# A change to a kernel

A Trainium2 kernel in raw Bass. Each change is traced through the code before it is run; then its result is given, and at the end why.

## The inputs

From the reference program:

~~~python
kernel_name = 'mk_gps_d2_gnn_r16_c71a63'
~~~

The reference program's inputs, by name, type and shape:

~~~text
x: float32 [625, 512]
src: int32 [20000]
dst: int32 [20000]
edge_weight: float32 [20000]
L0_gnn_weight: float32 [512, 512]
L0_mix_Wq: float32 [512, 512]
L0_mix_bq: float32 [512]
L0_mix_Wk: float32 [512, 512]
L0_mix_bk: float32 [512]
L0_mix_Wv: float32 [512, 512]
L0_mix_bv: float32 [512]
L0_mix_Wp: float32 [512, 512]
L0_mix_bp: float32 [512]
L0_ffn_ln1_g: float32 [512]
L0_ffn_ln1_b: float32 [512]
L0_ffn_Wq: float32 [512, 512]
L0_ffn_bq: float32 [512]
L0_ffn_Wk: float32 [512, 512]
L0_ffn_bk: float32 [512]
L0_ffn_Wv: float32 [512, 512]
L0_ffn_bv: float32 [512]
L0_ffn_Wo: float32 [512, 512]
L0_ffn_bo: float32 [512]
L0_ffn_gate_W: float32 [512, 8]
L0_ffn_gate_b: float32 [8]
L0_ffn_W1: float32 [8, 512, 2048]
L0_ffn_b1: float32 [8, 2048]
L0_ffn_W2: float32 [8, 2048, 512]
L0_ffn_b2: float32 [8, 512]
L1_gnn_Wq: float32 [2, 512, 512]
L1_gnn_bq: float32 [2, 512]
L1_gnn_Wk: float32 [2, 512, 512]
L1_gnn_Wv: float32 [2, 512, 512]
L1_gnn_Wo: float32 [2, 512, 512]
L1_gnn_bo: float32 [2, 512]
L1_gnn_W1: float32 [2, 128, 512]
L1_gnn_b1: float32 [2, 128]
L1_gnn_W2: float32 [2, 512, 128]
L1_gnn_b2: float32 [2, 512]
L1_gnn_g1: float32 [2, 512]
L1_gnn_beta1: float32 [2, 512]
L1_gnn_g2: float32 [2, 512]
L1_gnn_beta2: float32 [2, 512]
L1_gnn_ln_g: float32 [512]
L1_gnn_ln_b: float32 [512]
L1_mix_qkv_weight: float32 [1536, 512]
L1_mix_proj_weight: float32 [512, 512]
L1_mix_proj_bias: float32 [512]
L1_ffn_Wg: float32 [512, 8]
L1_ffn_W1: float32 [8, 512, 128]
L1_ffn_b1: float32 [8, 128]
L1_ffn_W2: float32 [8, 128, 512]
L1_ffn_b2: float32 [8, 512]
~~~

## The kernel

This version passes the check below. Parts that the changes do not touch are left out, as marked.

~~~python
from contextlib import ExitStack
import concourse.bass as bass
from concourse import mybir
F32 = mybir.dt.float32
BF16 = mybir.dt.bfloat16
FP16 = mybir.dt.float16
I32 = mybir.dt.int32
U32 = mybir.dt.uint32
F32R = mybir.dt.float32r
ALU = mybir.AluOpType
ACT = mybir.ActivationFunctionType
AX = mybir.AxisListType.X
N = 625
D = 512
P = 128
KC = D // P
NC = 5
NP = N // NC
EDGES = 20000
ET = EDGES // NP
GT = 6
KG = -(-ET // GT)
TP = ET + GT - 1
DW = 32
NW = -(-N // DW)
SW = N + 3
EX = 8
FF = 2048
FC = FF // P
TT = 64
MAXT = (N + EX * (TT - 1)) // TT
KT = -(-N // TT)
F1 = 128
HD = 64
PAIRS = D // (2 * HD)
ASCALE = HD ** -0.5
HALF = [(0, 312), (312, 313)]
PART = [(0, 2 * NP), (2 * NP, 3 * NP)]
WMIN = 64
SPLIT = [slice(0, 112), slice(112, NP)]
NO_EDGE = 1.0e30
EPS = 1e-5
COLS = {}
# ... lines 44 to 50 left out
NCOL = _n
ROWS = {n: i for i, n in enumerate(
    ["mix_bk", "mix_bv", "mix_bp", "ffn_bv", "ffn_bo", "ln1_g", "ln1_b", "ln_g", "ln_b", "proj_b"])}
RING = [("gnnW", "hp"), ("mixWq", "mq"), ("mixWk", "mk"), ("mixWv", "mv"), ("mixWp", "mM"), ("ffnWo", "ao"),
        ("gnnWo0", "wo0"), ("m1k", "nk"), ("m1q", "nq"), ("gnnWo1", "wo1"), ("m1v", "nv"), ("m1p", "nM")]
STAGES = {
# ... lines 57 to 64 left out
def staggered(product, turned):
    return [(product, 0), (product, 1), (product, 2), (turned, 0), (product, 3), (turned, 1), (product, 4),
            (turned, 2), (turned, 3), (turned, 4)]
ORDER = ["xnT0", "hp", "mq", "mk", "mv", "cntR", "mkv", "mks", "mM", "mz", "agg", staggered("mp", "yT"),
         6, staggered("ao", "tT"), "gate0", "rank", "xnT1", 6, "wo0", "nk", "ffa0", "ffb0", "nq", "nks", "nz",
         6, "wo1", "nv", "ffa1", "ffb1", "nkv", "nM", "gN", staggered("np", "zT"), "gate1", "h1a", "pb", "h1b", "o1"]
UNIT = []
POS = {}
SLOT = {}
OWNER = {}
COUNT = {s: k for s, (k, _) in STAGES.items()}
# ... lines 76 to 86 left out
def bank_owner(stage, i):
    n = SLOT[stage, i] - 8
    while n >= 0 and n not in OWNER:
        n -= 8
    return OWNER[n] if n >= 0 else None
def freed_count(engine, unit):
    return sum(e == engine for e in UNIT[:unit + 1])
def build(nc, ins, out):
    ctx = ExitStack()
    with ctx:
        def sem(name):
            return ctx.enter_context(nc.semaphore(name))
        def sb(name, shape, dt=F32):
            return ctx.enter_context(nc.sbuf_tensor(name, shape, dt))
        xres = sb("xres", [NP, NC, D])
        cnt_adj = sb("cnt_adj", [NP, NC, N])
        ident = sb("ident", [P, P])
# ... lines 104 to 106 left out
        onesf = sb("onesf", [P, P])
        diag = sb("diag", [P, P])
        upper = sb("upper", [NP, NP])
# ... lines 110 to 115 left out
        small = sb("small", [P, 688])
# ... lines 117 to 119 left out
        AR = EW1_SIZE + 30893
        arena = sb("arena", [P, AR])
        def at(off, p, *dims):
            n = 1
            for d in dims:
                n *= d
            v = arena[0:p, off:off + n]
            if len(dims) == 2:
                return v.rearrange("p (a b) -> p a b", b=dims[1])
            if len(dims) == 3:
                return v.rearrange("p (a b c) -> p a b c", b=dims[1], c=dims[2])
            return v
        o_ring = 8192
        o_T = o_ring + 2 * KC * D
        o_N = o_T + 3 * KC * N
        o_A = o_N + 3 * NC * D
        o_M = o_A + 8500
        ring = [at(o_ring + i * KC * D, P, KC, D) for i in range(2)]
        T1, T2, T3 = [at(o_T + i * KC * N, P, KC, N) for i in range(3)]
        N1, N2, N3 = [at(o_N + i * NC * D, NP, NC, D) for i in range(3)]
        WT = at(o_N + 2 * NC * D, NP, NC, N)
        o_D = o_N + 2 * NC * D + NC * N + 3
        assert o_D + TP * 2 * DW <= AR
        hot_dst = arena[0:NP, o_D:o_D + TP * 2 * DW].bitcast(BF16)
        hot_dst4 = hot_dst.rearrange("p (t v d) -> p t v d", v=4, d=DW)
        o_cnt = EW1_SIZE - NC * N
        cntT = at(o_cnt, NP, NC, N)
        mixv = at(0, NP, NC, D)
        assert NC * D <= o_cnt
        oa = [0]
        def take(p, *dims, dt=F32):
            n = 1
            for d in dims:
                n *= d
            w = n if dt in (F32, I32) else (n + 1) // 2
            v = arena[0:p, oa[0]:oa[0] + w]
            oa[0] += w
# ... lines 157 to 167 left out
        win_i, low_i = take(NP, ET, dt=I32), take(NP, ET, dt=I32)
        win, srcf, key = take(NP, ET), take(NP, ET), take(NP, TP)
        w_hi, w_mid, w_rest = take(NP, ET), take(NP, ET), take(NP, ET)
        low = take(NP, TP, dt=FP16)
        w_part = take(NP, 3, TP, dt=BF16)
        iota_src, iota_dst = take(NP, SW + 1, dt=FP16), take(NP, DW, dt=FP16)
# ... lines 174 to 181 left out
        w_cols = take(NW, 3)
        w_loops = take(NW, WMIN)
        n_i = take(NW, 2, dt=I32)
        bounds = take(1, WMIN, dt=I32)
# ... lines 186 to 196 left out
        PT = at(o_p, NP, 2 * NC, 2 * NP)
# ... lines 198 to 208 left out
        GN = at(o_A + 3600, NP, NC, D)
# ... lines 210 to 224 left out
        PB = take(P, 2, N)
        hb = take(P, 4, 320)
        h1T = at(o_T + KC * N, P, EX, N)
        psum = ctx.enter_context(nc.psum_tensor("psum", [P, 8 * 512], F32))
        def bank(b, p, w, off=0):
            return psum[0:p, 512 * b + off:512 * b + off + w]
        xs_dram = nc.dram_tensor("token_rows", [(MAXT + 2) * TT, D], F32, kind="Internal").ap()
        ys_dram = nc.dram_tensor("expert_rows", [MAXT * TT, D], F32, kind="Internal").ap()
        unit_full, freed_a, freed_v = sem("unit_full"), sem("freed_a"), sem("freed_v")
        ld_edges, ld_const, ld_rows = sem("ld_edges"), sem("ld_const"), sem("ld_rows")
        ld_x = sem("ld_x")
        ld_ring = [sem(f"ld_ring{i}") for i in range(2)]
        ld_ff = sem("ld_ff")
        consts = sem("consts")
        dve = sem("dve")
        ln_var, ln_sd, ln_out = sem("ln_var"), sem("ln_sd"), sem("ln_out")
        bn_var, bn_sd, bn_out = sem("bn_var"), sem("bn_sd"), sem("bn_out")
        win_ready, win_turned = sem("win_ready"), sem("win_turned")
        range_in, range_turned = sem("range_in"), sem("range_turned")
        range_cols, range_cum = sem("range_cols"), sem("range_cum")
        range_rows, range_ready = sem("range_rows"), sem("range_ready")
        dst_one, dst_parts = sem("dst_one"), sem("dst_parts")
        hot_ready, hot_free = sem("hot_ready"), sem("hot_free")
        win_full, cnt_out = sem("win_full"), sem("cnt_out")
        parts_out, part_sum, wt_out = sem("parts_out"), sem("part_sum"), sem("wt_out")
        fm_min, fm_exp = sem("fm_min"), sem("fm_exp")
        token_rows, x_biased = sem("token_rows"), sem("x_biased")
        diag_small = sem("diag_small")
        idx_ready, scale_5 = sem("idx_ready"), sem("scale_5")
        x_bp, y_bo = sem("x_bp"), sem("y_bo")
        mask_max, mask_ln, mask_out = sem("mask_max"), sem("mask_ln"), sem("mask_out")
        nbq_ready = sem("nbq_ready")
        A = []
        for a in range(3):
            A.append({n: sem(f"att{a}_{n}") for n in (
# ... lines 260 to 264 left out
        M = {n: sem(f"moe_{n}") for n in (
# ... lines 266 to 272 left out
        def full(eng, stage, i):
            eng.wait_ge(unit_full, POS[stage, i % COUNT[stage]] + 1)
        def stage_out(eng, stage, upto=None):
            e = STAGES[stage][1]
            eng.wait_ge(freed_a if e == "a" else freed_v, freed_count(e, POS[stage, (upto or COUNT[stage]) - 1]))
        def unit_bank(stage, i):
            return SLOT[stage, i] % 8
        def out_sem(stage, i):
            return freed_a if STAGES[stage][1] == "a" else freed_v
# ... lines 282 to 285 left out
        def window_ranges(engine):
            _, values = nc.values_load_multi_w_load_instructions(bounds[0:1, 0:NW], engines=[engine], min_val=1,
                                                                 max_val=NW * KG * 16384 + 64 * ET + KG)
            return values
        def tile_range(eng, packed):
            return (eng.snap((packed >> 6) & 255, min_val=0, max_val=ET - 1), eng.snap(packed & 63, min_val=1, max_val=KG),
                    eng.snap(packed >> 14, min_val=0, max_val=(NW - 1) * KG))
        @block.sync
        def _(sp):
            sp.dma_start(srci, ins["src"]).then_inc(ld_edges, 16)
            sp.dma_start(dsti, ins["dst"]).then_inc(ld_edges, 16)
            sp.dma_start(wgt, ins["edge_w"]).then_inc(ld_edges, 16)
            for p in SPLIT:
                sp.dma_start(xres[p], ins["x"][p]).then_inc(ld_x, 16)
            sp.wait_ge(ld_x, 32)
            sp.dma_start(ring[0], ins["gnnW"]).then_inc(ld_ring[0], 16)
            sp.wait_ge(ld_ring[0], 16)
            sp.dma_start(ring[1], ins["mixWq"]).then_inc(ld_ring[1], 16)
            sp.dma_start(cols[:], ins["cols"]).then_inc(ld_const, 16)
            sp.dma_start(gate_b[:], ins["gate_b"].partition_broadcast(NP)).then_inc(ld_const, 16)
            sp.dma_start(b2rows[:], ins["l1_b2"]).then_inc(ld_const, 16)
            sp.dma_start(gateW[:, 0:KC * EX], ins["gateW"]).then_inc(ld_const, 16)
            sp.dma_start(gateW1[:, 0:KC * EX], ins["gateW1"]).then_inc(ld_const, 16)
            def ring_load(n):
                full(sp, RING[n - 2][1], -1)
                sp.dma_start(ring[n % 2], ins[RING[n][0]]).then_inc(ld_ring[n % 2], 16)
            def attention_loads(a, name, between=lambda: None):
                s = A[a]
                def load(i):
                    if i:
                        sp.wait_ge(s["proj"], 6 * (i - 1) + 4)
                    sp.dma_start(aw[:, 0:1], ins[name][i][:, 0:1]).then_inc(s["wq"], 16)
                    sp.dma_start(aw[:, 1:2], ins[name][i][:, 1:2]).then_inc(s["wk"], 16)
                    if i:
                        sp.wait_ge(s["proj"], 6 * (i - 1) + 6)
                    sp.dma_start(aw[:, 2:3], ins[name][i][:, 2:3]).then_inc(s["wv"], 16)
                load(0)
                between()
                for i in range(1, PAIRS):
                    load(i)
            ring_load(2)
            sp.wait_ge(win_full, NW)
            for p in SPLIT:
                sp.dma_start(rows[p], ins["rows"].partition_broadcast(p.stop - p.start)).then_inc(ld_rows, 16)
            ring_load(3)
            ring_load(4)
            full(sp, "mkv", -1)
            sp.dma_start(EW1[0], ins["moeW1"][0]).then_inc(M["first0"], 16)
            def att0_between():
                ring_load(5)
            attention_loads(0, "att0", att0_between)
            def first_weights(buf, expert):
                sp.dma_start(EW1[buf], ins["moeW1"][expert]).then_inc(M[f"first{buf}"], 16)
            def second_weights(buf, expert):
                sp.dma_start(EW2[buf], ins["moeW2"][expert]).then_inc(M[f"second{buf}"], 16)
                for q in range(2):
                    sp.dma_start(eb2[buf][q * TT:(q + 1) * TT, :],
                                 ins["moe_b2"][expert, q * (D // 2):(q + 1) * (D // 2)].partition_broadcast(TT)
                                 ).then_inc(M[f"second{buf}"], 16)
# ... lines 345 to 361 left out
            def ff_loads(l):
                sp.dma_start(ffW1[:], ins[f"ffW1_{l}"]).then_inc(ld_ff, 16)
                sp.dma_start(ffW2[:], ins[f"ffW2_{l}"]).then_inc(ld_ff, 16)
            def later_loads():
                for n in range(6, 8):
                    ring_load(n)
                ff_loads(0)
                sp.dma_start(l1W1, ins["l1W1"]).then_inc(l1w, 16)
                sp.dma_start(l1W2, ins["l1W2"]).then_inc(l1w, 16)
            attention_loads(1, "att1", later_loads)
            def later_loads_2():
                for n in range(8, 11):
                    ring_load(n)
                full(sp, "ffb0", -1)
                ff_loads(1)
# ... lines 377 to 379 left out
            for c in range(NC):
                sp.wait_ge(x_done, c + 1)
                for p in SPLIT:
                    sp.dma_start(out[p, c, :], xres[p, c, :]).then_inc(stored, 16)
            sp.wait_ge(stored, 32 * NC)
        @block.gpsimd
        def _(pool):
            def head_blocks(hd, ready, n):
                blocks = lambda t: t[:].rearrange("p (b d) -> p b d", d=hd)
                pool.affine_select(out=blocks(diag), in_=blocks(onesf), compare_op=ALU.is_gt, fill=0.0, base=1,
                                   pattern=[[-hd, P // hd], [0, hd]], channel_multiplier=1).then_inc(ready, 1)
                pool.wait_ge(ready, n)
                pool.affine_select(out=blocks(diag), in_=blocks(diag), compare_op=ALU.is_gt, fill=0.0, base=hd,
                                   pattern=[[hd, P // hd], [0, hd]], channel_multiplier=-1).then_inc(ready, 1)
# ... lines 394 to 475 left out
            for n, name in enumerate(["ln_b", "proj_b"]):
                for c in range(NC):
                    if n:
                        pool.wait_ge(x_biased, c + 1)
                    pool.tensor_tensor(xres[:, c, :], xres[:, c, :], row(name), ALU.add).then_inc(x_biased, 1)
        @block.tensor
        def _(pe):
            def take_bank(stage, i):
                n = bank_owner(stage, i)
                if n is not None:
                    e = UNIT[n]
                    pe.wait_ge(freed_a if e == "a" else freed_v, freed_count(e, n))
                return unit_bank(stage, i)
            def turn_chunk(stage, src, c):
                b = take_bank(stage, c)
                for k in range(KC):
                    mm = pe.transpose(bank(b, P, NP, NP * k), src[:, c, k * P:(k + 1) * P], ident[0:NP, 0:NP])
                mm.then_inc(unit_full, 1)
            def rows_to_cols(stage, src, ready):
                for c in range(NC):
                    ready(c)
                    turn_chunk(stage, src, c)
            def ring_ready(n):
                pe.wait_ge(ld_ring[n % 2], 16 * (n // 2 + 1))
            def product_chunk(stage, srcT, w, c):
                b = take_bank(stage, c)
                for k in range(KC):
                    mm = pe.matmul(bank(b, NP, D), srcT[:, k, c * NP:(c + 1) * NP], w[:, k, :],
                                   start=(k == 0), stop=(k == KC - 1))
                mm.then_inc(unit_full, 1)
            def product_rows(stage, srcT, n):
                ring_ready(n)
                for c in range(NC):
                    product_chunk(stage, srcT, ring[n % 2], c)
            def product_cols(stage, srcT, n, also=lambda b: None):
                ring_ready(n)
                for m in range(KC):
                    for h, (o, w) in enumerate(HALF):
                        b = take_bank(stage, 2 * m + h)
                        also(b)
                        for k in range(KC):
                            mm = pe.matmul(bank(b, P, w), ring[n % 2][:, k, m * P:(m + 1) * P],
                                           srcT[:, k, o:o + w], start=(k == 0), stop=(k == KC - 1))
                        mm.then_inc(unit_full, 1)
            pe.wait_ge(consts, 16)
            pe.wait_ge(win_ready, 1)
            for s in range(2):
                mm = pe.transpose(bank(7, ET // 2, NP, NP * s), win[:, s * (ET // 2):(s + 1) * (ET // 2)],
                                  ident[0:NP, 0:NP])
            mm.then_inc(win_turned, 1)
            pe.wait_ge(range_in, 1)
            for s in range(2):
                mm = pe.transpose(bank(6, NW, ET // 2, (ET // 2) * s), t_in[:, s, :], ident[0:ET // 2, 0:ET // 2])
            mm.then_inc(range_turned, 1)
            pe.wait_ge(range_cols, 1)
            pe.matmul(bank(5, NW, WMIN), upper[0:NW, 0:NW], w_loops, start=True, stop=True).then_inc(range_cum, 1)
            rows_to_cols("xnT0", N1, lambda c: pe.wait_ge(ln_out, c + 1))
            stage_out(pe, "xnT0")
            pe.wait_ge(range_cols, 2)
            pe.matmul(bank(4, 1, WMIN), w_cols[:, 2:3], ident[0:NW, 0:WMIN],
                      start=True, stop=True).then_inc(range_rows, 1)
            product_rows("hp", T1, 0)
            pe.wait_ge(range_ready, 1)
            ranges = window_ranges(mybir.EngineType.PE)
            def window_banks(w):
                return 512 * (2 * (w % 4))
            pe.wait_ge(dst_one, 1)
            pe.wait_ge(dst_parts, 3)
            stage_out(pe, "hp")
            for w in range(NW):
                first, k, before = tile_range(pe, ranges[w])
                o = window_banks(w)
                if w >= 4:
                    pe.wait_ge(parts_out, w - 3)
                for q in range(2):
                    mm = pe.matmul(psum[:, o + 512 * q:o + 512 * q + WMIN], zero_bf[:, :], iota_src[:, 0:WMIN],
                                   start=True, stop=False, skip_group_check=True)
                if w == 0:
                    mm.then_inc(hot_free, GT)
                with pe.Fori(0, k) as j:
# ... lines 556 to 568 left out
            def window_out(b):
                w = NW - 4 + b // 2
                pe.wait_ge(parts_out, w + 1)
            product_cols("mq", T1, 1, window_out)
            product_rows("mk", T1, 2)
            product_rows("mv", T1, 3)
            pe.wait_ge(cnt_out, NW)
            for c in range(NC):
                b = take_bank("cntR", 2 * c)
# ... lines 578 to 582 left out
            def key_values(stage, kr, vr):
                b = take_bank(stage, 0)
                for m in range(KC):
                    for c in range(NC):
                        mm = pe.matmul(bank(b, P, P, P * m), vr[:, c, m * P:(m + 1) * P], kr[:, c, m * P:(m + 1) * P],
                                       start=(c == 0), stop=(c == NC - 1))
                mm.then_inc(unit_full, 1)
            def key_sums(stage, kr):
                b = take_bank(stage, 0)
                for m in range(KC):
                    for c in range(NC):
                        mm = pe.matmul(bank(b, P, P, P * m), kr[:, c, m * P:(m + 1) * P], onesf[0:NP, :],
                                       start=(c == 0), stop=(c == NC - 1))
                mm.then_inc(unit_full, 1)
            def denominators(stage, qT):
                for m in range(KC):
                    for h, (o, w) in enumerate(HALF):
                        b = take_bank(stage, 2 * m + h)
                        pe.matmul(bank(b, P, w), k_blocks[:, m, :], qT[:, m, o:o + w],
                                  start=True, stop=True).then_inc(unit_full, 1)
            def folded_weights(stage, n):
                ring_ready(n)
                for m in range(KC):
                    b = take_bank(stage, m)
                    pe.matmul(bank(b, P, D), kv_blocks[:, m, :], ring[n % 2][:, m, :],
                              start=True, stop=True).then_inc(unit_full, 1)
            stage_out(pe, "mk")
            stage_out(pe, "mv")
# ... lines 611 to 616 left out
            denominators("mz", T2)
            pe.wait_ge(wt_out, NW)
            for c in range(NC):
                b = take_bank("agg", c)
# ... lines 621 to 626 left out
            def turned_when_normal(stage, src, n, c):
                pe.wait_ge(ln_out, n * NC + c + 1)
                turn_chunk(stage, src, c)
# ... lines 630 to 696 left out
                def context(u):
                    i, c = divmod(u, NC)
                    pe.wait_ge(s["pTc"], 3 * u + 3)
                    if c == 0:
                        pe.wait_ge(s["vc"], 2 * i + 2)
                    for j in range(NC):
                        for h in range(2):
                            mm = pe.matmul(psum[h * HD:(h + 1) * HD, 5 * 512 + 256:5 * 512 + 256 + NP],
                                           vv[i % 2][:, j, h * HD:(h + 1) * HD],
                                           PT[:, u % 2 * NC + j, h * NP:(h + 1) * NP],
                                           start=(j == 0), stop=(j == NC - 1))
                    mm.then_inc(s["av"], 1)
# ... lines 709 to 730 left out
            def early_ao(c, ctx):
                if c == 0:
                    ring_ready(5)
                pe.wait_ge(ctx, (PAIRS - 1) * NC + c + 1)
                product_chunk("ao", T2, ring[5 % 2], c)
# ... lines 736 to 739 left out
            def gate_chunk(b, srcT, W, c):
                for k in range(KC):
                    mm = pe.matmul(bank(b, NP, WMIN, WMIN * c), srcT[:, k, c * NP:(c + 1) * NP],
                                   W[:, k * EX:k * EX + WMIN], start=(k == 0), stop=(k == KC - 1))
                return mm
# ... lines 745 to 766 left out
            def tile_columns(n):
                pe.wait_ge(M["xs"], n * 16 + 16)
                pe.matmul(bank(5, P, TT), xs[:, 0:P], ident[0:TT, 0:TT], start=True, stop=True)
                for k4 in range(1, KC):
                    mm = pe.transpose(bank(5, P, TT, TT * k4), xs[:, k4 * P:(k4 + 1) * P], ident[0:TT, 0:TT])
                mm.then_inc(M["xsT"], 1)
# ... lines 773 to 811 left out
                def out_unit(n):
                    m, (o, w) = n % KC, PART[n // KC]
                    b = take_bank(f"wo{l}", n)
                    for k in range(KC):
                        mm = pe.matmul(bank(b, P, w), ring[(6 + 3 * l) % 2][:, k, m * P:(m + 1) * P], T3[:, k, o:o + w],
                                       start=(k == 0), stop=(k == KC - 1))
                    mm.then_inc(unit_full, 1)
                def early_out(n, ctx):
                    if n == 0:
                        ring_ready(6 + 3 * l)
                        pe.wait_ge(ctx, (PAIRS - 1) * NC + 2)
                    out_unit(n)
# ... lines 824 to 878 left out
            def hidden(stage, first):
                for n in range(COUNT[stage]):
                    f, h = divmod(first + n, 2)
                    o, w = HALF[h]
                    b = take_bank(stage, n)
                    for k in range(KC):
                        mm = pe.matmul(bank(b, P, w), l1W1[:, k, f * P:(f + 1) * P], T1[:, k, o:o + w],
                                       start=(k == 0), stop=(k == KC - 1))
                    mm.then_inc(unit_full, 1)
# ... lines 888 to 897 left out
            for c in range(NC):
                b = take_bank("o1", c)
                for f in range(EX):
# ... lines 901 to 904 left out
                    pe.matmul(bank(b, NP, D), h1T[:, f, c * NP:(c + 1) * NP], l1W2[:, f, :], start=(f == 0), stop=False)
                pe.matmul(bank(b, NP, D), twos[:], b2rows[:], start=False, stop=True).then_inc(unit_full, 1)
        @block.scalar
        def _(act):
            def chunk_view(b):
                return bank(b, P, KC * NP).rearrange("p (k n) -> p k n", k=KC)
            def cols_out(stage, dst):
                for c in range(NC):
                    full(act, stage, c)
                    act.activation(dst[:, :, c * NP:(c + 1) * NP], chunk_view(unit_bank(stage, c)),
                                   ACT.Copy).then_inc(freed_a, 1)
            def rows_out(stage, dst, func=ACT.Copy):
                for c in range(NC):
                    full(act, stage, c)
                    act.activation(dst[:, c, :], bank(unit_bank(stage, c), NP, D), func).then_inc(freed_a, 1)
            def deviation(n):
                act.wait_ge(ln_var, NC * (n + 1))
                act.activation(small[0:NP, 40:45], small[0:NP, 30:35], ACT.Sqrt).then_inc(ln_sd, NC)
            def chunk_deviation(n, c):
                act.wait_ge(ln_var, NC * n + c + 1)
                act.activation(small[0:NP, 40 + c:41 + c], small[0:NP, 30 + c:31 + c], ACT.Sqrt).then_inc(ln_sd, 1)
            def chunk_cols_out(stage, dst, c):
                full(act, stage, c)
                act.activation(dst[:, :, c * NP:(c + 1) * NP], chunk_view(unit_bank(stage, c)),
                               ACT.Copy).then_inc(freed_a, 1)
            deviation(0)
            cols_out("xnT0", T1)
            rows_out("hp", N2)
            for w in range(NW):
                act.wait_ge(win_full, w + 1)
                o, n = 512 * (2 * (w % 4)), min(DW, N - DW * w)
                sums = psum[0:NP, o:o + NC * P].rearrange("p (c x) -> p c x", x=P)
                act.activation(cntT[:, :, DW * w:DW * w + n], sums[:, :, 3 * DW:3 * DW + n], ACT.Copy).then_inc(cnt_out, 1)
                if w >= 2:
                    act.wait_ge(wt_out, w - 1)
                act.activation(parts[w % 2], sums[:, :, 0:3 * DW], ACT.Copy).then_inc(parts_out, 1)
            def feature_exps(units):
                for n in units:
                    act.wait_ge(fm_min, n + 1)
                    p, w = (P, HALF[n % 2][1]) if n < 8 else (NP, D)
                    act.activation(fm[0:p, 1, 0:w], fm[0:p, 0, 0:w], ACT.Exp).then_inc(fm_exp, 1)
# ... lines 946 to 950 left out
            act.wait_ge(M["st"], 16)
            def folded_out(stage, dst):
                for m in range(KC):
                    full(act, stage, m)
                    act.activation(dst[:, m, :], bank(unit_bank(stage, m), P, D), ACT.Copy).then_inc(freed_a, 1)
            act.wait_ge(wt_out, NW)
            folded_out("mM", Mw[0])
            for c in range(NC):
# ... lines 959 to 962 left out
            def attention(a, bk):
                s = A[a]
                def projected(i, n):
                    act.wait_ge(s["proj"], 6 * i + n + 1)
                    o, w = HALF[n // 2]
                    src = bank(6 + n % 2, P, w)
                    if n in (0, 3):
                        act.activation(qt[i % 2][:, o:o + w], src, ACT.Identity, bias=nbq[:, i + a * KC:i + a * KC + 1],
                                       scale=-ASCALE).then_inc(s["qk"], 1)
                    elif bk:
                        act.activation(kt[i % 2][:, o:o + w], src, ACT.Identity, bias=col(bk, i)).then_inc(s["qk"], 1)
                    else:
                        act.activation(kt[i % 2][:, o:o + w], src, ACT.Copy).then_inc(s["qk"], 1)
                def exponentials(u):
                    for h in range(2):
                        act.wait_ge(s["max"], 2 * u + h + 1)
                        n = 2 * (u % 3) + h
                        act.activation(Sx[u % 3][h], Sx[u % 3][h], ACT.Exp, bias=small[0:NP, 80 + n:81 + n], scale=-1.0,
                                       accum_out=small[0:NP, 120 + n:121 + n]).then_inc(s["exp"], 1)
                def turned_out(u):
                    if u >= 2:
                        act.wait_ge(s["av"], u - 1)
                    for h in range(2):
                        act.wait_ge(s["pT"], 3 * u + h + 1)
                        act.activation(PT[:, u % 2 * NC:u % 2 * NC + 4, h * NP:(h + 1) * NP],
                                       bank(3 + h, NP, 4 * NP).rearrange("p (j n) -> p j n", j=4),
                                       ACT.Copy).then_inc(s["pTc"], 1)
                    act.wait_ge(s["pT"], 3 * u + 3)
                    act.activation(PT[:, u % 2 * NC + 4, :], bank(5, NP, 2 * NP), ACT.Copy).then_inc(s["pTc"], 1)
                act.activation(small[0:1, 95 + a:96 + a], onesf[0:1, 0:1], ACT.Exp)
                for n in range(4):
# ... lines 994 to 1009 left out
            def token_cols(c):
                full(act, "tT", c)
                for k in range(KC):
                    i_ = act.activation(T3[:, k, c * NP:(c + 1) * NP], bank(unit_bank("tT", c), P, NP, NP * k),
                                        ACT.Identity, bias=col("ln1_b", k), scale=col("ln1_g", k))
                i_.then_inc(freed_a, 1)
# ... lines 1016 to 1043 left out
            def batch_deviation(n):
                act.wait_ge(bn_var, n + 1)
                act.activation(small[:, 40:44], small[:, 30:34], ACT.Sqrt).then_inc(bn_sd, 1)
# ... lines 1047 to 1071 left out
            def scaled_rows(c):
                act.wait_ge(scale_5, c + 1)
                act.activation(N1[:, c, :], xres[:, c, :], ACT.Identity, bias=small[0:NP, 65 + c:66 + c],
                               scale=small[0:NP, 60 + c:61 + c]).then_inc(ln_out, 1)
# ... lines 1076 to 1086 left out
            for w in range(2):
                for h, (o, n) in enumerate([(0, 4 * NP), (4 * NP, NP)]):
                    full(act, "pb", 2 * w + h)
                    act.activation(PB[:, w, o:o + n], bank(unit_bank("pb", 2 * w + h), P, n), ACT.Copy).then_inc(freed_a, 1)
            for n in range(16):
                f, h = divmod(n, 2)
# ... lines 1093 to 1097 left out
        def _(ve):
            done = [0]
            def link(ins_):
                done[0] += 1
                ins_.then_inc(dve, 1)
                ve.wait_ge(dve, done[0])
            def chunk_stats(src, c):
                return ve.bn_stats(small[0:NP, 6 * c:6 * c + 6], src[:, c, :])
            def norm_moments():
                for c in range(NC):
                    i_ = ve.bn_aggr(small[0:NP, 50 + 2 * c:52 + 2 * c], small[0:NP, 6 * c:6 * c + 6])
                link(i_)
                mv = small[0:NP, 50:60].rearrange("p (c t) -> p c t", t=2)
                ve.tensor_scalar(small[0:NP, 30:35], mv[:, :, 1], EPS, None, ALU.add).then_inc(ln_var, NC)
            def norm_scales(n):
                ve.wait_ge(ln_sd, NC * (n + 1))
                link(ve.reciprocal(small[0:NP, 60:65], small[0:NP, 40:45]))
            def chunk_moments(src, c):
                mv = small[0:NP, 50 + 2 * c:52 + 2 * c]
                link(chunk_stats(src, c))
                link(ve.bn_aggr(mv, small[0:NP, 6 * c:6 * c + 6]))
                ve.tensor_scalar(small[0:NP, 30 + c:31 + c], mv[:, 1:2], EPS, None, ALU.add).then_inc(ln_var, 1)
            def chunk_normal(n, src, dst, c):
                rstd = small[0:NP, 60 + c:61 + c]
                ve.wait_ge(ln_sd, NC * n + c + 1)
                link(ve.reciprocal(rstd, small[0:NP, 40 + c:41 + c]))
                ve.tensor_scalar(dst[:, c, :], src[:, c, :], small[0:NP, 50 + 2 * c:51 + 2 * c], rstd,
                                 ALU.subtract, ALU.mult).then_inc(ln_out, 1)
            def norm_apply(n, src, dst):
                mv = small[0:NP, 50:60].rearrange("p (c t) -> p c t", t=2)
                norm_scales(n)
                for c in range(NC):
                    i_ = ve.tensor_scalar(dst[:, c, :], src[:, c, :], mv[:, c, 0:1], small[0:NP, 60 + c:61 + c],
                                          ALU.subtract, ALU.mult)
                    i_.then_inc(ln_out, 1)
            def layer_norm(n, src, dst):
                norm_moments()
                norm_apply(n, src, dst)
            ve.wait_ge(ld_edges, 48)
            ve.tensor_scalar(low_i, dsti, DW - 1, None, ALU.bitwise_and)
            ve.tensor_copy(srcf, srci)
            ve.tensor_scalar(w_hi.bitcast(I32), wgt.bitcast(I32), -65536, None, ALU.bitwise_and)
            ve.memset(key[:, ET:TP], -1.0)
            ve.memset(low[:, ET:TP], 0.0)
            ve.memset(w_part[:, :, ET:TP], 0.0)
            link(ve.tensor_scalar(win_i, dsti, DW.bit_length() - 1, None, ALU.logical_shift_right))
            ve.tensor_copy(win, win_i).then_inc(win_ready, 1)
            ve.wait_ge(win_ready, 1)
            ve.tensor_copy(low[:, 0:ET], low_i)
            ve.tensor_copy(w_part[:, 0, 0:ET], w_hi)
            ve.scalar_tensor_tensor(key[:, 0:ET], win, 1024.0, srcf, ALU.mult, ALU.add)
            link(ve.tensor_tensor(w_rest, wgt, w_hi, ALU.subtract))
            link(ve.tensor_scalar(w_mid.bitcast(I32), w_rest.bitcast(I32), -65536, None, ALU.bitwise_and))
            ve.tensor_copy(w_part[:, 1, 0:ET], w_mid)
            ve.tensor_tensor(w_part[:, 2, 0:ET], w_rest, w_mid, ALU.subtract)
            ve.wait_ge(consts, 16)
            ve.wait_ge(win_turned, 1)
            turned = bank(7, ET // 2, 2 * NP).rearrange("p (s n) -> p s n", s=2)
            ve.tensor_reduce(t_lo, turned, AX, ALU.min)
            link(ve.tensor_reduce(t_hi, turned, AX, ALU.max))
            for s in range(2):
                i_ = ve.tensor_scalar(t_in[:, s, :], iota_w, t_lo[:, s:s + 1], None, ALU.is_ge)
            link(i_)
            for s in range(2):
                i_ = ve.scalar_tensor_tensor(t_in[:, s, :], iota_w, t_hi[:, s:s + 1], t_in[:, s, :], ALU.is_le, ALU.mult)
            i_.then_inc(range_in, 1)
            ve.wait_ge(ld_x, 32)
            for c in range(NC):
                i_ = chunk_stats(xres, c)
            link(i_)
            norm_moments()
            ve.wait_ge(range_turned, 1)
            for v in range(2):
                link(ve.tensor_tensor(w_scan, bank(6, NW, ET), iota_t[:, v, :], ALU.mult))
                link(ve.tensor_reduce(w_end[:, v:v + 1], w_scan, AX, ALU.max))
            link(ve.tensor_scalar(w_end[:, 2:3], w_end[:, 1:2], -1.0, float(ET), ALU.mult, ALU.add))
            link(ve.tensor_scalar(w_cols[:, 0:1], w_end[:, 2:3], float(ET - 1), None, ALU.min))
            link(ve.tensor_tensor(w_end[:, 3:4], w_end[:, 0:1], w_cols[:, 0:1], ALU.subtract))
            link(ve.tensor_scalar(w_end[:, 4:5], w_end[:, 3:4], 1.0, float(GT - 1), ALU.max, ALU.add))
            link(ve.tensor_scalar(n_i[:, 0:1], w_end[:, 4:5], float(65536 // GT + 1), None, ALU.mult))
            link(ve.tensor_scalar(n_i[:, 1:2], n_i[:, 0:1], 16, None, ALU.logical_shift_right))
            ve.tensor_copy(w_loops, n_i[:, 1:2].to_broadcast([NW, WMIN])).then_inc(range_cols, 1)
            ve.scalar_tensor_tensor(w_cols[:, 1:2], w_cols[:, 0:1], 64.0, n_i[:, 1:2], ALU.mult,
                                    ALU.add)
            norm_apply(0, xres, N1)
            ve.wait_ge(range_cum, 1)
            ve.scalar_tensor_tensor(w_cols[:, 2:3], bank(5, NW, 1), 16384.0, w_cols[:, 1:2], ALU.mult,
                                    ALU.add).then_inc(range_cols, 1)
            ve.tensor_tensor(hot_dst4[:, :, 3, :], low.unsqueeze(2).to_broadcast([NP, TP, DW]),
                             iota_dst.unsqueeze(1).to_broadcast([NP, TP, DW]), ALU.is_equal).then_inc(dst_one, 1)
            ve.wait_ge(range_rows, 1)
            ve.tensor_copy(bounds, bank(4, 1, WMIN)).then_inc(range_ready, 1)
            ve.wait_ge(dst_one, 1)
            for v in range(3):
                ve.tensor_tensor(hot_dst4[:, :, v, :], hot_dst4[:, :, 3, :],
                                 w_part[:, v, :].unsqueeze(2).to_broadcast([NP, TP, DW]), ALU.mult).then_inc(dst_parts, 1)
            ve.wait_ge(range_ready, 1)
            ranges = window_ranges(mybir.EngineType.DVE)
            for w in range(NW):
                first, k, before = tile_range(ve, ranges[w])
                with ve.Fori(0, k) as j:
                    for s in range(GT):
                        e = nc.s_assert_within(first + j * GT + s, 0, TP - 1,
                                               skip_runtime_bounds_check_because="a window's tiles end below TP")
                        ve.wait_ge(hot_free, (before + j) * GT + s + 1)
                        ve.tensor_scalar(one_src[:, s, :], iota_src[:, 0:SW], float(1024 * w), key[:, bass.ds(e, 1)],
                                         ALU.add, ALU.is_equal).then_inc(hot_ready, 1)
            ve.wait_ge(ld_const, 16 * 5)
            for n in range(8):
# ... lines 1207 to 1228 left out
            def mask_count(c):
                full(ve, "cntR", 2 * c + 1)
                o = 512 * unit_bank("cntR", 2 * c) + 12
                ve.tensor_scalar(lnc[c % 2], psum[0:NP, o:o + N], 1.0, None, ALU.max).then_inc(mask_max, 1)
                ve.tensor_scalar(cnt_adj[:, c, :], psum[0:NP, o:o + N], 0.5, NO_EDGE, ALU.is_lt,
                                 ALU.mult).then_inc(freed_v, 2)
            mask_count(0)
            for c in range(NC):
# ... lines 1237 to 1239 left out
                ve.wait_ge(freed_v, freed_count("v", POS["cntR", 2 * c + 1]))
                ve.tensor_tensor(cnt_adj[:, c, :], cnt_adj[:, c, :], lnc[c % 2], ALU.subtract).then_inc(mask_out, 1)
                ve.wait_ge(mask_out, c + 1)
            def diagonal_blocks(stage, dst):
                full(ve, stage, 0)
                ve.tensor_tensor(dst, bank(unit_bank(stage, 0), P, KC * P).rearrange("p (m n) -> p m n", m=KC),
                                 diag[:].unsqueeze(1).to_broadcast([P, KC, P]), ALU.mult).then_inc(freed_v, 1)
            def add_normal(stage, base, ready, n, total, dst):
                for c in range(NC):
                    full(ve, stage, c)
                    ve.wait_ge(ready, c + 1)
                    ve.tensor_tensor(total[:, c, :], bank(unit_bank(stage, c), NP, D), base[:, c, :],
                                     ALU.add).then_inc(freed_v, 1)
                    ve.wait_ge(freed_v, freed_count("v", POS[stage, c]))
                    chunk_moments(total, c)
                    if c:
                        chunk_normal(n, total, dst, c - 1)
                chunk_normal(n, total, dst, NC - 1)
            diagonal_blocks("mkv", kv_blocks)
            diagonal_blocks("mks", k_blocks)
            for n in range(8):
# ... lines 1261 to 1264 left out
                link(ve.reciprocal(z, bank(unit_bank("mz", n), P, w)))
                ve.tensor_tensor(T2[:, m, o:o + w], T2[:, m, o:o + w], z, ALU.mult).then_inc(freed_v, 1)
            for c in range(NC):
                full(ve, "agg", c)
# ... lines 1269 to 1279 left out
                def values(i, n):
                    ve.wait_ge(s["proj"], 6 * i + n + 1)
                    c, w = (0, 3) if n == 4 else (3, 2)
                    src_ = bank(6 + n % 2, NP, P * w).rearrange("p (c d) -> p c d", d=P)
                    if bv:
                        b_ = rows[:, ROWS[bv], i * P:(i + 1) * P].unsqueeze(1).to_broadcast([NP, w, P])
                        ve.tensor_tensor(vv[i % 2][:, c:c + w, :], src_, b_, ALU.add).then_inc(s["vc"], 1)
                    else:
                        ve.tensor_copy(vv[i % 2][:, c:c + w, :], src_).then_inc(s["vc"], 1)
                def largest(u):
                    ve.wait_ge(s["score"], u + 1)
                    if u >= 3:
                        ve.wait_ge(s["pT"], 3 * (u - 2))
                    for h, o in ((0, 0), (1, 1536 - N)):
                        n = 2 * (u % 3) + h
                        mask = cnt_adj[:, u % NC, :] if a else zero_col.to_broadcast([NP, N])
                        ve.tensor_tensor_reduce(Sx[u % 3][h], psum[0:NP, o:o + N], mask, 1.0, NO_EDGE / 10, ALU.add,
                                                ALU.min, small[0:NP, 80 + n:81 + n]).then_inc(s["max"], 1)
                def scaled(u):
                    n = 2 * (u % 3)
                    total, inv = small[0:NP, 120 + n:122 + n], small[0:NP, 140 + n:142 + n]
                    ve.wait_ge(s["exp"], 2 * u + 2)
                    ve.tensor_scalar(total, total, 1.0e-16, None, ALU.add).then_inc(s["sum"], 1)
                    ve.wait_ge(s["sum"], 2 * u + 1)
                    ve.reciprocal(inv, total).then_inc(s["sum"], 1)
                    ve.wait_ge(s["sum"], 2 * u + 2)
                    for h in range(2):
                        ve.tensor_scalar(Sx[u % 3][h], Sx[u % 3][h], inv[:, h:h + 1], None,
                                         ALU.mult).then_inc(s["prob"], 1)
                def context_out(u):
                    i, c = divmod(u, NC)
                    ve.wait_ge(s["av"], u + 1)
                    ve.tensor_copy(dst[:, i, c * NP:(c + 1) * NP],
                                   psum[:, 5 * 512 + 256:5 * 512 + 256 + NP]).then_inc(s["ctx"], 1)
# ... lines 1314 to 1399 left out
            def tile_columns(n):
                ve.wait_ge(M["xsT"], n + 1)
                ve.tensor_copy(xsT.rearrange("p a b -> p (a b)"), bank(5, P, KC * TT)).then_inc(M["xsTv"], 1)
# ... lines 1403 to 1445 left out
            def add_cols(stage, base, bias, parts, also=lambda n: None):
                for n in range(8):
                    if parts is PART:
                        m, (o, w) = n % KC, PART[n // KC]
                    else:
                        m, (o, w) = n // 2, HALF[n % 2]
                    full(ve, stage, n)
                    ve.scalar_tensor_tensor(T2[:, m, o:o + w], bank(unit_bank(stage, n), P, w), col(bias, m),
                                            base[:, m, o:o + w], ALU.add, ALU.add).then_inc(freed_v, 1)
                    also(n)
                ve.wait_ge(freed_v, freed_count("v", POS[stage, 7]))
            def divide_queries(n):
                m, (o, w) = n // 2, HALF[n % 2]
                stage_out(ve, "nz", n + 1)
                link(ve.reciprocal(Zs[:, m, o:o + w], Zs[:, m, o:o + w]))
                i_ = ve.tensor_tensor(Q2[:, m, o:o + w], Q2[:, m, o:o + w], Zs[:, m, o:o + w], ALU.mult)
                if n == 7:
                    link(i_)
# ... lines 1464 to 1490 left out
            def row_scales(c):
                rstd = small[0:NP, 60 + c:61 + c]
                ve.wait_ge(ln_sd, NC * 5 + c + 1)
                link(ve.reciprocal(rstd, small[0:NP, 40 + c:41 + c]))
                ve.scalar_tensor_tensor(small[0:NP, 65 + c:66 + c], small[0:NP, 50 + 2 * c:51 + 2 * c], -1.0, rstd,
                                        ALU.mult, ALU.mult).then_inc(scale_5, 1)
# ... lines 1497 to 1532 left out
def kernel(**inputs):
# ... lines 1534 to 1537 left out
    def as_rows(x):
        return x.reshape(NC, NP, D).transpose(1, 0, 2)
    def edges(x):
        return x.reshape(ET, NP).T
    def weight(w):
        return w.reshape(w.shape[0] // P, P, w.shape[1]).transpose(1, 0, 2)
    def pair_weights(q, k, v):
        w = np.stack([q, k, v]).reshape(3, KC, P, PAIRS, P)
        return w.transpose(3, 2, 0, 1, 4)
# ... lines 1547 to 1577 left out
    ins = {k[3:]: nc.dram_tensor(k, v.shape, mybir.dt.from_np(v.dtype), kind="ExternalInput").ap()
           for k, v in arrays.items()}
    out = nc.dram_tensor("out_rows", [NP, NC, D], F32, kind="ExternalOutput").ap()
# ... lines 1581 to 1584 left out
~~~

## The check

Each version is built for the chip and then run in the instruction-level simulator with its race detector on. The run must end, and the outputs must be finite and agree with the reference within bounds. A version can fail by a data race, a semaphore race, a deadlock, NaN or inf, wrong values, a read of memory that it has not written, or a refusal by the build. The simulator fills memory that was never written with NaN and refuses most reads of bytes that still belong to an earlier tile. The race detector takes semaphore waits and drains, with what follows from them, as order. Queue order serves between TensorE's matmuls and transposes, except in the row-tile case below; on another engine it does not order a compute instruction's write after an earlier compute instruction's read, whatever the distance. It also counts as data races, when nothing orders them, two engines on one PSUM bank and 32-partition quadrant, reads included; two matmuls from different row tiles of one tiling mode into one bank and quadrant; and two Pool instructions in which different Q7 cores both read or both write the same 16 partitions, the cores being counted from each operand's start partition. A wait on an engine's compute instruction covers its earlier compute instructions. Most reads of SBUF or PSUM bytes last written under another tensor's name are refused, padding included.

## Change 1, to the kernel above

~~~diff
--- before.py
+++ after.py
@@ -141,6 +141,7 @@
         o_D = o_N + 2 * NC * D + NC * N + 3
         assert o_D + TP * 2 * DW <= AR
         hot_dst = arena[0:NP, o_D:o_D + TP * 2 * DW].bitcast(BF16)
+        tile_halves = [slice(0, TP // 2), slice(TP // 2, TP)]
         hot_dst4 = hot_dst.rearrange("p (t v d) -> p t v d", v=4, d=DW)
         o_cnt = EW1_SIZE - NC * N
         cntT = at(o_cnt, NP, NC, N)
@@ -244,6 +245,8 @@
         range_cols, range_cum = sem("range_cols"), sem("range_cum")
         range_rows, range_ready = sem("range_rows"), sem("range_ready")
         dst_one, dst_parts = sem("dst_one"), sem("dst_parts")
+        edge_low, edge_parts, wide_low, wide_parts = (
+            sem("edge_low"), sem("edge_parts"), sem("wide_low"), sem("wide_parts"))
         hot_ready, hot_free = sem("hot_ready"), sem("hot_free")
         win_full, cnt_out = sem("win_full"), sem("cnt_out")
         parts_out, part_sum, wt_out = sem("parts_out"), sem("part_sum"), sem("wt_out")
@@ -295,8 +298,6 @@
             sp.dma_start(srci, ins["src"]).then_inc(ld_edges, 16)
             sp.dma_start(dsti, ins["dst"]).then_inc(ld_edges, 16)
             sp.dma_start(wgt, ins["edge_w"]).then_inc(ld_edges, 16)
-            for p in SPLIT:
-                sp.dma_start(xres[p], ins["x"][p]).then_inc(ld_x, 16)
             sp.wait_ge(ld_x, 32)
             sp.dma_start(ring[0], ins["gnnW"]).then_inc(ld_ring[0], 16)
             sp.wait_ge(ld_ring[0], 16)
@@ -527,20 +528,24 @@
             for s in range(2):
                 mm = pe.transpose(bank(6, NW, ET // 2, (ET // 2) * s), t_in[:, s, :], ident[0:ET // 2, 0:ET // 2])
             mm.then_inc(range_turned, 1)
-            pe.wait_ge(range_cols, 1)
-            pe.matmul(bank(5, NW, WMIN), upper[0:NW, 0:NW], w_loops, start=True, stop=True).then_inc(range_cum, 1)
             rows_to_cols("xnT0", N1, lambda c: pe.wait_ge(ln_out, c + 1))
             stage_out(pe, "xnT0")
+            ring_ready(0)
+            product_chunk("hp", T1, ring[0], 0)
+            pe.wait_ge(range_cols, 1)
+            pe.matmul(bank(2, NW, WMIN), upper[0:NW, 0:NW], w_loops, start=True, stop=True).then_inc(range_cum, 1)
+            product_chunk("hp", T1, ring[0], 1)
             pe.wait_ge(range_cols, 2)
-            pe.matmul(bank(4, 1, WMIN), w_cols[:, 2:3], ident[0:NW, 0:WMIN],
+            pe.matmul(bank(3, 1, WMIN), w_cols[:, 2:3], ident[0:NW, 0:WMIN],
                       start=True, stop=True).then_inc(range_rows, 1)
-            product_rows("hp", T1, 0)
+            for c in range(2, NC):
+                product_chunk("hp", T1, ring[0], c)
             pe.wait_ge(range_ready, 1)
             ranges = window_ranges(mybir.EngineType.PE)
             def window_banks(w):
                 return 512 * (2 * (w % 4))
-            pe.wait_ge(dst_one, 1)
-            pe.wait_ge(dst_parts, 3)
+            pe.wait_ge(dst_one, 2)
+            pe.wait_ge(dst_parts, 6)
             stage_out(pe, "hp")
             for w in range(NW):
                 first, k, before = tile_range(pe, ranges[w])
@@ -927,8 +932,24 @@
                 full(act, stage, c)
                 act.activation(dst[:, :, c * NP:(c + 1) * NP], chunk_view(unit_bank(stage, c)),
                                ACT.Copy).then_inc(freed_a, 1)
+            for p in SPLIT:
+                act.dma_start(xres[p], ins["x"][p]).then_inc(ld_x, 16)
+            act.wait_ge(consts, 2)
+            act.activation(small[0:1, 94:95], onesf[0:1, 0:1], ACT.Sqrt)
+            def widened(dst, src, t, ready):
+                n = t.stop - t.start
+                act.activation(dst[:, t, :], src[:, t].unsqueeze(2).to_broadcast([NP, n, DW]), ACT.Copy).then_inc(ready, 1)
+            act.wait_ge(edge_low, 1)
+            for t in tile_halves:
+                widened(hot_dst4[:, :, 3, :], low, t, wide_low)
+            act.wait_ge(edge_parts, 3)
+            widened(hot_dst4[:, :, 0, :], w_part[:, 0, :], tile_halves[0], wide_parts)
             deviation(0)
+            widened(hot_dst4[:, :, 0, :], w_part[:, 0, :], tile_halves[1], wide_parts)
             cols_out("xnT0", T1)
+            for v in (1, 2):
+                for t in tile_halves:
+                    widened(hot_dst4[:, :, v, :], w_part[:, v, :], t, wide_parts)
             rows_out("hp", N2)
             for w in range(NW):
                 act.wait_ge(win_full, w + 1)
@@ -1143,13 +1164,13 @@
             link(ve.tensor_scalar(win_i, dsti, DW.bit_length() - 1, None, ALU.logical_shift_right))
             ve.tensor_copy(win, win_i).then_inc(win_ready, 1)
             ve.wait_ge(win_ready, 1)
-            ve.tensor_copy(low[:, 0:ET], low_i)
-            ve.tensor_copy(w_part[:, 0, 0:ET], w_hi)
+            ve.tensor_copy(low[:, 0:ET], low_i).then_inc(edge_low, 1)
+            ve.tensor_copy(w_part[:, 0, 0:ET], w_hi).then_inc(edge_parts, 1)
             ve.scalar_tensor_tensor(key[:, 0:ET], win, 1024.0, srcf, ALU.mult, ALU.add)
             link(ve.tensor_tensor(w_rest, wgt, w_hi, ALU.subtract))
             link(ve.tensor_scalar(w_mid.bitcast(I32), w_rest.bitcast(I32), -65536, None, ALU.bitwise_and))
-            ve.tensor_copy(w_part[:, 1, 0:ET], w_mid)
-            ve.tensor_tensor(w_part[:, 2, 0:ET], w_rest, w_mid, ALU.subtract)
+            ve.tensor_copy(w_part[:, 1, 0:ET], w_mid).then_inc(edge_parts, 1)
+            ve.tensor_tensor(w_part[:, 2, 0:ET], w_rest, w_mid, ALU.subtract).then_inc(edge_parts, 1)
             ve.wait_ge(consts, 16)
             ve.wait_ge(win_turned, 1)
             turned = bank(7, ET // 2, 2 * NP).rearrange("p (s n) -> p s n", s=2)
@@ -1166,6 +1187,7 @@
                 i_ = chunk_stats(xres, c)
             link(i_)
             norm_moments()
+            norm_apply(0, xres, N1)
             ve.wait_ge(range_turned, 1)
             for v in range(2):
                 link(ve.tensor_tensor(w_scan, bank(6, NW, ET), iota_t[:, v, :], ALU.mult))
@@ -1177,20 +1199,24 @@
             link(ve.tensor_scalar(n_i[:, 0:1], w_end[:, 4:5], float(65536 // GT + 1), None, ALU.mult))
             link(ve.tensor_scalar(n_i[:, 1:2], n_i[:, 0:1], 16, None, ALU.logical_shift_right))
             ve.tensor_copy(w_loops, n_i[:, 1:2].to_broadcast([NW, WMIN])).then_inc(range_cols, 1)
-            ve.scalar_tensor_tensor(w_cols[:, 1:2], w_cols[:, 0:1], 64.0, n_i[:, 1:2], ALU.mult,
-                                    ALU.add)
-            norm_apply(0, xres, N1)
+            link(ve.scalar_tensor_tensor(w_cols[:, 1:2], w_cols[:, 0:1], 64.0, n_i[:, 1:2], ALU.mult,
+                                         ALU.add))
             ve.wait_ge(range_cum, 1)
-            ve.scalar_tensor_tensor(w_cols[:, 2:3], bank(5, NW, 1), 16384.0, w_cols[:, 1:2], ALU.mult,
+            ve.scalar_tensor_tensor(w_cols[:, 2:3], bank(2, NW, 1), 16384.0, w_cols[:, 1:2], ALU.mult,
                                     ALU.add).then_inc(range_cols, 1)
-            ve.tensor_tensor(hot_dst4[:, :, 3, :], low.unsqueeze(2).to_broadcast([NP, TP, DW]),
-                             iota_dst.unsqueeze(1).to_broadcast([NP, TP, DW]), ALU.is_equal).then_inc(dst_one, 1)
             ve.wait_ge(range_rows, 1)
-            ve.tensor_copy(bounds, bank(4, 1, WMIN)).then_inc(range_ready, 1)
-            ve.wait_ge(dst_one, 1)
+            ve.tensor_copy(bounds, bank(3, 1, WMIN)).then_inc(range_ready, 1)
+            for h, t in enumerate(tile_halves):
+                ve.wait_ge(wide_low, h + 1)
+                ve.tensor_tensor(hot_dst4[:, t, 3, :], hot_dst4[:, t, 3, :],
+                                 iota_dst.unsqueeze(1).to_broadcast([NP, t.stop - t.start, DW]),
+                                 ALU.is_equal).then_inc(dst_one, 1)
+            ve.wait_ge(dst_one, 2)
             for v in range(3):
-                ve.tensor_tensor(hot_dst4[:, :, v, :], hot_dst4[:, :, 3, :],
-                                 w_part[:, v, :].unsqueeze(2).to_broadcast([NP, TP, DW]), ALU.mult).then_inc(dst_parts, 1)
+                for h, t in enumerate(tile_halves):
+                    ve.wait_ge(wide_parts, 2 * v + h + 1)
+                    ve.tensor_tensor(hot_dst4[:, t, v, :], hot_dst4[:, t, v, :], hot_dst4[:, t, 3, :],
+                                     ALU.mult).then_inc(dst_parts, 1)
             ve.wait_ge(range_ready, 1)
             ranges = window_ranges(mybir.EngineType.DVE)
             for w in range(NW):
~~~

### Trace

1. The hunks in order.
 - `tile_halves`: slices 0..82 and 82..165 of TP = 160 + 6 - 1 = 165.
 - Four new semaphores: `edge_low`, `edge_parts`, `wide_low`, `wide_parts`.
 - SP: the two `xres` loads leave the queue; `sp.wait_ge(ld_x, 32)` stays.
 - PE: the range matmuls move from banks 5 and 4 to banks 2 and 3, placed between `hp` chunks; the waits become `dst_one` 2 and `dst_parts` 6.
 - ACT: the `xres` loads, a Sqrt into `small[0:1, 94:95]`, and eight broadcast copies into `hot_dst4`.
 - DVE, edges: increments on `low` and on the three `w_part` writes.
 - DVE: `norm_apply(0, ...)` moves ahead of `range_turned`; `w_cols[:, 1:2]` gains a link; banks 2 and 3 are read; `hot_dst4` is now computed in place, in halves.

2. Slices and addresses. TP // 2 = 82, so the halves hold 82 and 83 tiles and cover 165. o_T = 8192 + 4096 = 12288, o_N = 19788, and o_D = 19788 + 5120 + 3125 + 3 = 28036. The region takes 165 * 64 = 10560 words and ends at 38596. N1 ends at 22348, N2 at 24908, WT at 28033. `hot_dst` is therefore disjoint from T1, N1, N2 and WT. Can ACT's much earlier write hit a live temporary? The `take` cursor starts at 0, and the printed edge arrays use a few thousand words. Lines inside `take` are left out, but nothing printed moves the cursor to 28036.

3. The `xres` load. ACT issues both DMAs before any wait, each adding 16 to `ld_x`. SP and DVE wait for 32, the full total, so no partial count is consumed. The Trainium skill's DMA page allows plain DMAs from the ACT queue. SP issues all three edge loads before its own `ld_x` wait, so neither queue blocks the other's start.

4. The table preload. `act.wait_ge(consts, 2)` precedes a read of `onesf[0:1, 0:1]`. Is `onesf` written by count 2? Pool's constant lines are left out; the printed `head_blocks` only reads `onesf`. This cannot be settled from the printed lines. The destination, column 94, meets none of these printed columns of `small`: 0..69, 80..85, 95 + a, 120.., 140..

5. ACT's sources. The pad columns of `low` and `w_part` are memset by DVE before `link(... win_i ...)`. `low[:, 0:ET]` carries `edge_low` 1, and the three parts raise `edge_parts` to 3 in DVE order. ACT waits for 1 and then for 3, which covers data and pads. Could these bytes be overwritten while ACT still reads? The EW1 load waits for `mkv`, which PE computes after the window loop, which follows `dst_parts` 6, which DVE reaches only after `wide_parts` 6. ACT's own cntT writes require `win_full`, beyond the same chain.

6. The copies. Halves of index 3 raise `wide_low` to 1 and 2. v0h0, v0h1, v1h0, v1h1, v2h0, v2h1 raise `wide_parts` from 1 to 6. DVE waits for 2 * v + h + 1: first trip 1, v=1 h=0 gives 3, last trip 6. All match the issue order. Values of `low` are 0..31, exact in BF16, and the parts already are BF16, so Copy through FP32 keeps them. The source is a stride-0 innermost read and both sides lie in SBUF.

7. The in-place DVE steps. `hot_dst4[:, t, 3, :]` is compared with `iota_dst`, element onto the same element; BF16 and FP16 inputs are converted by element. `ve.wait_ge(dst_one, 2)` orders both halves before they are read as a multiplicand. Meanwhile ACT writes indices 0..2. These are separate 64-byte runs from index 3, so no byte is shared. The product per element is w_part times one-hot, as before. PE waits for `dst_one` 2 and `dst_parts` 6, the totals of 2 and 3 * 2.

8. PSUM banks. `xnT0` has five units, banks 0..4, and `hp` then takes 5, 6, 7, 0, 1. The window_out mapping agrees: `mq` starts at bank 2, owned by w = 17 there. `hp` chunk 0 enters bank 5 with no owner, and bank 5 no longer carries range data. Chunk 1 enters bank 6, where DVE reads the turned ranges twice. Does a wait cover that? Yes: `pe.wait_ge(range_cols, 1)` stands before chunk 1, and that increment follows the linked `w_scan` reads. Chunk 2 enters bank 7, whose DVE reads precede `range_in`, already waited for. Chunks 3 and 4 take banks 0 and 1, freed by `stage_out(pe, "xnT0")`.

9. Banks 2 and 3. ACT's reads of `xnT0` chunks 2 and 3 end before either range matmul, by the same `stage_out`. DVE reads bank 2 after `range_cum` 1 and raises `range_cols` to 2. It reads bank 3 after `range_rows` 1 and raises `range_ready`. PE reuses banks 2 and 3 at w = 1, after `pe.wait_ge(range_ready, 1)`, which covers both reads. The Trainium skill's PSUM page makes a collision a matter of bank and quadrant; no two engines meet here.

10. DVE reorder. `norm_moments()` raises `ln_var` to 5, ACT's `deviation(0)` raises `ln_sd` to 5, and `norm_apply` starts with that wait and links the reciprocal. The old `norm_apply` also separated the `w_cols[:, 1:2]` write from its read through its link. The new `link(...)` supplies that order directly, needed because DVE's pipeline drain does not make same-engine read-after-write safe.

11. Deadlock walk. ACT waits for `edge_low` and `edge_parts`, both posted by DVE before any wait on ACT's compute. DVE then needs `win_turned` (PE), `ld_x` (ACT, already issued) and `ln_sd` (ACT after v0h0, no later dependency). PE posts `range_turned` before waiting for `ln_out`. DVE posts `ln_out` 5, then `range_cols` 1. PE finishes `xnT0` with ACT's cols_out, runs `hp` 0, consumes `range_cols` 1 and posts `range_cum`. DVE posts `range_cols` 2, PE posts `range_rows`, DVE posts `range_ready`. ACT's last four copies wait for nothing, and `rows_out("hp")` follows them. Chunks 3 and 4 need only `xnT0` freed. No cycle exists.

12. Semaphore ownership. Each new semaphore has one incrementing engine and one direction of wait. Four more stay plausible under the 256 on the core, of which some are reserved; the exact total rests on left-out lists.

13. Weighing. No printed line yields a fault. The riskiest new access is the in-place use of `hot_dst4`, closed by `ve.wait_ge(wide_parts, 2 * v + h + 1)`. Next comes bank 6 under `hp` chunk 1, closed by `pe.wait_ge(range_cols, 1)`. The residue is whether `consts` 2 covers `onesf`; otherwise the forecast is a pass.

Verdict before the run: it passes the check (chance of passing: 83 in 100).

### Result

The version passed the check. It also gave the right result on a Trainium2 chip.

## Why change 1 passed

A near version failed with a data race:

~~~text
RaceCondition: Single-core race (core 0)
READ(arena) without proper synchronization with prior op WRITE(arena) which is DVE instruction #50, but this READ is only synchronized with DVE instructions through #49.
Prior Instruction I-8755 : DVE TensorScalarPtr out=[dt.float32@arena_set+4928:[[39085, 20], [1, 1]]] in=[dt.float32@arena_set+4927:[[39085, 20], [1, 1]], 64, dt.int32@arena_set+4995:[[39085, 20], [1, 1]]] op0=AluOpType.mult reverse0=False op1=AluOpType.add reverse1=False apply_transpose=False is_tensor_scalar_addr=False is_scalar_tensor_tensor=True is_tensor_tensor_scan=False negate_second_output=False 
[cut]
~~~

From that version to this one:

~~~diff
--- before.py
+++ after.py
@@ -1200,6 +1200,6 @@
             link(ve.tensor_scalar(n_i[:, 1:2], n_i[:, 0:1], 16, None, ALU.logical_shift_right))
             ve.tensor_copy(w_loops, n_i[:, 1:2].to_broadcast([NW, WMIN])).then_inc(range_cols, 1)
-            ve.scalar_tensor_tensor(w_cols[:, 1:2], w_cols[:, 0:1], 64.0, n_i[:, 1:2], ALU.mult,
-                                    ALU.add)
+            link(ve.scalar_tensor_tensor(w_cols[:, 1:2], w_cols[:, 0:1], 64.0, n_i[:, 1:2], ALU.mult,
+                                         ALU.add))
             ve.wait_ge(range_cum, 1)
             ve.scalar_tensor_tensor(w_cols[:, 2:3], bank(2, NW, 1), 16384.0, w_cols[:, 1:2], ALU.mult,
~~~

The place most easily broken is the read of `w_cols[:, 1:2]` by the DVE instruction that forms `w_cols[:, 2:3]`. Before the change, `norm_apply(0, xres, N1)` stood between write and read, and the `link` on its reciprocal made DVE wait past the write. The change moves `norm_apply` ahead of `ve.wait_ge(range_turned, 1)`, so that order is lost. The remaining `ve.wait_ge(range_cum, 1)` does not supply it: PE raises `range_cum` after `range_cols` 1, which is posted by the `w_loops` copy, one instruction before the write.

The new `link(ve.scalar_tensor_tensor(w_cols[:, 1:2], ...))` increments `dve` on the write and waits for it. The near version differs only in lacking it. Its message names the write at arena column 4928 with multiplier 64 as DVE #50, with the read synchronised through #49. The reader is cut from the message; the only printed read of that column is the next `scalar_tensor_tensor`. Counting the printed DVE instructions puts the `w_loops` copy at #49 and the write at #50.

The deciding rule, from the message and the Trainium skill's VectorE page, is that DVE issue order and its DRAIN do not make a same-engine read after write safe. The new handoffs between DVE and ACT, in both directions, hold too: `edge_low`, `edge_parts`, `wide_low` and `wide_parts` are each waited for before the bytes are used.

The trace in hindsight. Step 10 decided it: it saw that the old `norm_apply` link separated the write of `w_cols[:, 1:2]` from its read, and that the new `link(...)` replaces it. Steps 8 and 9 close the bank moves, with `range_cols` 1 before `hp` chunk 1 in bank 6. The recounted addresses, 28036 to 38596, and the six `wide_parts` counts hold. Step 4 left open whether `consts` 2 covers `onesf`; the pass settles this for the simulator's check. Steps 2, 8 and 12 leaned partly on left-out lines: the body of `take`, the slot assignment and the full semaphore list. Step 13 named the in-place `hot_dst4` work and bank 6 as the riskiest places and did not list the `w_cols` read, which is where the near version broke.

To carry over. When a block holding a linked instruction is moved out from between a DVE write and a DVE read of the same bytes, check which remaining wait covers that write; a wait on PE covers DVE only up to the increment PE had waited for, directly or through another engine.
